# Graph network layer: edge sums, node MLP, normalization and gated update

A Trainium2 kernel in raw Bass, and a series of changes to it. Each change is traced through the code, then its result is given.

The kernel runs in stages (`prepare`, `sum_over_dst`, `node_network`, `make_tables`, `sum_over_src`, `gates`) over 49 blocks of 128 nodes, with the running features and sums kept in the SBUF tile `acc`. SP and GpSimd move data, plain and indirect, TensorE does the transposes and matmuls into PSUM, ScalarE the activations and PSUM copies, and VectorE the sums and statistics. Every stage opens its own tiles and semaphores in an `ExitStack`, and many working tiles have two or four slots that successive blocks take in rotation. Counted semaphores order the engines against each other, and the `Chain` helper makes VectorE wait for its own previous instruction. DMA semaphores count 16 per transfer, and slots are refilled only after a wait that covers their last use.

## The inputs

The reference program's inputs, by name, type and shape:

~~~text
x: float32 [6250, 256]
src: int32 [206250]
dst: int32 [206250]
edge_attr_64: float32 [206250, 64]
edge_weight: float32 [206250]
edge_weight_n2: float32 [206250]
L0_gnn_eps: float32 []
L0_gnn_ee_w1: float32 [64, 256]
L0_gnn_ee_b1: float32 [256]
L0_gnn_ee_w2: float32 [256, 256]
L0_gnn_ee_b2: float32 [256]
L0_gnn_w1: float32 [256, 1024]
L0_gnn_b1: float32 [1024]
L0_gnn_g1: float32 [1024]
L0_gnn_be1: float32 [1024]
L0_gnn_w2: float32 [1024, 1024]
L0_gnn_b2: float32 [1024]
L0_gnn_g2: float32 [1024]
L0_gnn_be2: float32 [1024]
L0_gnn_w3: float32 [1024, 256]
L0_gnn_b3: float32 [256]
L0_gnn_bn_g: float32 [256]
L0_gnn_bn_b: float32 [256]
L1_gnn_gamma: float32 [256]
L1_gnn_beta: float32 [256]
L1_gnn_W_in: float32 [256, 256]
L1_gnn_b_in: float32 [256]
L1_gnn_W_out: float32 [256, 256]
L1_gnn_b_out: float32 [256]
L1_gnn_W_x2i: float32 [512, 512]
L1_gnn_b_x2i: float32 [512]
L1_gnn_W_h2h: float32 [256, 512]
~~~

## The kernel

This version passes the check below. Parts that the changes do not touch are left out, as marked.

~~~python
from contextlib import ExitStack, contextmanager
import concourse.bass as bass
from concourse import mybir
P = 128
ALU = mybir.AluOpType
ACT = mybir.ActivationFunctionType
F32 = mybir.dt.float32
I32 = mybir.dt.int32
AX = mybir.AxisListType.X
NODES = 6250
EDGES = 206250
C = 256
EC = 64
H = 1024
CC = C // P
HC = H // P
NB = -(-NODES // P)
NP = NB * P
LAST = NODES - (NB - 1) * P
T = 4
GE = T * P
U = 4
NG = -(-EDGES // (GE * U)) * U
NT = NG * T
EP = NG * GE
SG = NG + NB - 1
SG = -(-SG // U) * U
STORE = 7
PAD_DMAS = 16
ST = 8
LN_EPS = 1e-5
BUCKET_SHIFT = 7
GROUP_SHIFT = 9
assert 1 << BUCKET_SHIFT == P and 1 << GROUP_SHIFT == GE
def gnn_kernel(nc, a, out):
    with ExitStack() as whole:
        def scratch(name, shape, dt):
            return nc.dram_tensor(name, shape, dt, kind="Internal").ap()
# ... lines 39 to 50 left out
        sb = lambda name, shape, dt=F32: whole.enter_context(nc.sbuf_tensor(name, shape, dt))
# ... lines 52 to 65 left out
class Chain:
    def __init__(self, engine, sem):
        self.engine, self.sem, self.before, self.steps = engine, sem, 0, 0
    def then(self, ins):
        self.steps += 1
        ins.then_inc(self.sem, 1)
        self.engine.wait_ge(self.sem, self.before + self.steps)
    @contextmanager
    def loop(self, engine, start, end, per):
        began = self.steps
        with engine.Fori(start, end) as i:
            self.before = (i - start) * per
            yield i
        assert self.steps - began == per, self.steps - began
        self.before, self.steps = 0, began + per * (end - start)
class Names:
    def __init__(self, nc, stage, stack):
        self.nc, self.stage, self.stack = nc, stage, stack
    def sb(self, name, shape, dt=F32):
        return self.stack.enter_context(self.nc.sbuf_tensor(f"{self.stage}_{name}", shape, dt))
    def ps(self, name, shape, dt=F32):
        return self.stack.enter_context(self.nc.psum_tensor(f"{self.stage}_{name}", shape, dt))
    def sem(self, name):
        return self.stack.enter_context(self.nc.semaphore(f"{self.stage}_{name}"))
def row(v):
    return v.partition_broadcast(P)
def prepare(nc, a, dram, t):
    acc, dstf, ident = t["acc"], t["dstf"], t["ident"]
    with ExitStack() as s:
# ... lines 95 to 119 left out
        QG = NG // 4
# ... lines 121 to 139 left out
        def _(sp):
# ... lines 141 to 145 left out
            sp.dma_start(eps[:], row(a["eps"])).then_inc(loaded, 16)
            sp.dma_start(acc[:, :, 0:C], a["x"].rearrange("(b p) c -> p b c", p=P)).then_inc(x_loaded, 16)
            sp.wait_ge(pad_ready, 1)
            for q in range(PAD_DMAS):
# ... lines 150 to 166 left out
        def _(pool):
            nc.gpsimd.memset(ident[:], 0.0).then_inc(ident0, 1)
            nc.gpsimd.memset(before[:], 1.0).then_inc(ident0, 1)
            nc.gpsimd.iota(kcol[:], pattern=[[1, NB]], base=0, channel_multiplier=0,
                           allow_small_or_imprecise_dtypes=True).then_inc(iotas, 1)
            nc.gpsimd.iota(gid[:], pattern=[[1, U]], base=0, channel_multiplier=U,
                           allow_small_or_imprecise_dtypes=True).then_inc(iotas, 1)
            pool.wait_ge(ident0, 2)
            nc.gpsimd.affine_select(out=ident[:], in_=ident[:], compare_op=ALU.not_equal, fill=1.0, base=0,
                                    pattern=[[-1, P]], channel_multiplier=1).then_inc(pool_done, 1)
            nc.gpsimd.affine_select(out=before[:], in_=before[:], compare_op=ALU.is_gt, fill=0.0, base=0,
                                    pattern=[[1, P]], channel_multiplier=-1).then_inc(pool_done, 1)
        @block.tensor
        def _(pe):
            pe.wait_ge(pool_done, 2)
            pe.wait_ge(ranges, 2)
            for k in range(8):
                if k >= 2:
                    pe.wait_ge(turned_read, k - 1)
                nc.tensor.transpose(ps_t[0:QG, k % 2, 0:P], lohi[:, k % 2, (k // 2) * QG:(k // 2 + 1) * QG],
                                    ident[:]).then_inc(turned, 1)
            pe.wait_ge(counted, NB)
            nc.tensor.matmul(ps_count[:, 0, 0:NB], before[:], count[:], start=True, stop=True)
            nc.tensor.matmul(ps_count[:, 1, 0:NB], ones[:], count[:], start=True, stop=True).then_inc(prefixed, 1)
        @block.scalar
        def _(act):
            act.wait_ge(loaded, 96)
            act.wait_ge(x_loaded, 16)
            act.wait_ge(xb_ready, NB)
            act.dma_start(dram["x_plus_b2"].rearrange("(b p) c -> p b c", p=P), acc[:, :, C:2 * C]).then_inc(xb_stored, 16)
            act.wait_ge(xb_stored, 16)
            for b in range(NB):
                act.wait_ge(acc_ready, b + 1)
                nc.scalar.activation(acc[:, b, C:2 * C], b1[:], ACT.Relu)
        @block.vector
        def _(v):
            steps = [0]
            def then(ins):
                steps[0] += 1
                ins.then_inc(dve, 1)
                v.wait_ge(dve, steps[0])
# ... lines 208 to 228 left out
            for k in range(8):
                v.wait_ge(turned, k + 1)
                v.tensor_reduce(lohi_r[:, k // 2, k % 2:k % 2 + 1], ps_t[0:QG, k % 2, 0:P], AX,
                                ALU.max if k % 2 else ALU.min).then_inc(turned_read, 1)
            v.wait_ge(iotas, 2)
            for k in range(NB):
# ... lines 235 to 264 left out
            for b in range(NB):
                v.tensor_tensor(acc[:, b, C:2 * C], acc[:, b, 0:C], b2[:], ALU.add).then_inc(xb_ready, 1)
            then(v.tensor_scalar(eps[:], eps[:], 1.0, None, ALU.add))
            v.wait_ge(xb_ready, NB)
            for b in range(NB):
                v.scalar_tensor_tensor(out=acc[:, b, 0:C], in0=acc[:, b, 0:C], scalar=eps[:, 0:1],
                                       in1=acc[:, b, C:2 * C], op0=ALU.mult, op1=ALU.add).then_inc(acc_ready, 1)
def sum_over_dst(nc, a, dram, t, first):
    acc, dstf, windows = t["acc"], t["dstf"], t["windows"]
    parts = 2 if first else 1
    table = dram["x_plus_b2"] if first else dram["feat_in"]
    with ExitStack() as s:
# ... lines 277 to 304 left out
        def _(sp):
            if first:
                sp.dma_start(w1[0:EC, :], a["ee_w1"]).then_inc(consts, 16)
                sp.dma_start(w1[EC:EC + 1, :], a["ee_b1"].unsqueeze(0)).then_inc(consts, 16)
            else:
                sp.dma_start(iw[:, 0:NT], a["iw"]).then_inc(consts, 16)
            def load_attr(g, u):
                sp.wait_ge(hidden_ps, g * 2 + 2)
                sp.dma_start(attr[0:EC, u, :, :], a["edge_attr"].rearrange("e (g j p) -> e g j p", j=T, p=P)
                             [:, bass.ds(g, 1), :, :].rearrange("e g j p -> e (g j p)")
                             ).then_inc(attr_loaded[u], 16)
            with sp.Fori(0, NG // U) as i:
                for u in range(U):
                    g = i * U + u
                    sp.wait_ge(group_done, g + 1)
                    sp.dma_start(index[:, u, :], a["src"][:, bass.ds(g * T, T)]).then_inc(index_loaded[u], 16)
                    if first:
                        load_attr(g, u)
            if first:
                load_attr(NG, 0)
        @block.gpsimd
        def _(pool):
            nc.gpsimd.iota(iota[:], pattern=[[1, NP]], base=0, channel_multiplier=0,
                           allow_small_or_imprecise_dtypes=True).then_inc(iota_set, 1)
            with pool.Fori(0, NG // U) as i:
                for u in range(U):
                    pool.wait_ge(index_loaded[u], i * 16 + 16)
                    pool.sem_inc(turns, 1)
                    for j in range(T):
                        pool.indirect_dma_start(
                            out=rows[:, u, j, :], out_offset=None, in_=table,
                            in_offset=bass.IndirectOffsetOnAxis(ap=index[:, u, j:j + 1], axis=0),
                        ).then_inc(gathered[u], 16)
        @block.tensor
        def _(pe):
            def edge_network(g, u, count):
                pe.wait_ge(attr_loaded[u], count * 16)
                for m in range(2):
                    pe.wait_ge(hidden_ready, g * 2 + m + 1)
                    for j in range(2):
                        mm = nc.tensor.matmul(ps_h[:, m, j, :], attr[:, u, 2 * m + j, :], w1[:],
                                              start=j == 0, stop=j == 1, skip_group_check=True)
                    mm.then_inc(hidden_ps, 1)
            def window(target, hot, u, hu):
                for part in range(parts):
# ... lines 350 to 361 left out
            with pe.Fori(0, NG // U) as i:
                for u in range(U):
# ... lines 364 to 371 left out
                    pe.wait_ge(ps_free, g + 1)
                    window(ps[:, u % 2], onehot[:, u % 2], u, u % 2).then_inc(summed, 1)
                    with pe.If(low < high):
                        with pe.Fori(low, high) as b:
# ... lines 376 to 379 left out
        def _(act):
            if first:
                act.preload_act_table(ACT.Relu)
                act.sem_inc(hidden_ready, 2)
                def relu(g, hu):
                    act.wait_ge(group_done, g + 3)
                    for m in range(2):
                        act.wait_ge(hidden_ps, g * 2 + m + 1 + 2 * U)
                        nc.scalar.activation(hidden[:, hu, 2 * m:2 * m + 2, :], ps_h[:, m, :, :],
                                             ACT.Relu).then_inc(hidden_ready, 1)
                with act.Fori(0, NG // U) as i:
                    for u in range(U):
                        relu(i * U + u, u % 2)
                relu(NG, 0)
        @block.vector
        def _(v):
# ... lines 396 to 405 left out
            def one_hots(target, g, b):
# ... lines 407 to 414 left out
                return ins
            def add(source, b):
                sums = acc[:, bass.ds(b, 1), :].rearrange("p b (k c) -> p (b k) c", k=2)[:, 0:parts, :]
                return v.tensor_tensor(sums, sums, source[:, 0:parts, 0:C], ALU.add)
# ... lines 419 to 421 left out
            with v.Fori(0, NG // U) as i:
                for u in range(U):
# ... lines 424 to 427 left out
                    one_hots(onehot[:, (u + 1) % 2], g + 1, low_next).then_inc(onehot_ready, 1)
                    v.wait_ge(summed, g + 1)
                    v.wait_ge(ps_free, g + 2)
                    add(ps[:, u % 2], low).then_inc(ps_free, 1)
                    with v.If(low < high):
                        with v.Fori(low + 1, high + 1) as b:
# ... lines 434 to 436 left out
                            v.wait_ge(summed_x, done)
                            add(ps_x, b).then_inc(added_x, 1)
                            v.wait_ge(added_x, done)
                    v.sem_inc(group_done, 1)
def node_network(nc, a, dram, t):
    acc, ident = t["acc"], t["ident"]
    with ExitStack() as s:
# ... lines 444 to 487 left out
        LOADS = 13
# ... lines 489 to 491 left out
        def _(sp):
            sp.dma_start(w_ee[:], a["ee_w2"].rearrange("(c p) n -> p c n", p=P)).then_inc(loaded, 16)
            sp.dma_start(w1[:], a["w1"].rearrange("(c p) n -> p c n", p=P)).then_inc(loaded, 16)
            sp.dma_start(bias[:, 0, :], row(a["b1"])).then_inc(loaded, 16)
            sp.dma_start(bias[:, 1, :], row(a["b2"])).then_inc(loaded, 16)
            for k, (g, be) in enumerate((("g1", "be1"), ("g2", "be2"))):
                sp.dma_start(gain[:, k, :], a[g]).then_inc(loaded, 16)
                sp.dma_start(shift[:, k, :], a[be]).then_inc(loaded, 16)
            sp.dma_start(w2[:], a["w2"].rearrange("(c p) n -> p c n", p=P)).then_inc(loaded, 16)
            sp.dma_start(w3[:], a["w3"].rearrange("(c p) n -> p c n", p=P)).then_inc(loaded, 16)
            sp.dma_start(bias3[:], row(a["b3"])).then_inc(loaded, 16)
            sp.dma_start(bn_g[:], row(a["bn_g"])).then_inc(loaded, 16)
            sp.dma_start(bn_b[:], row(a["bn_b"])).then_inc(loaded, 16)
            def load(q, k):
                sp.dma_start(index[:, k, :], dram["edge_slot"][:, bass.ds(q * ST, ST)]
                             ).then_inc(slots_loaded[k], 16)
                sp.dma_start(record[:, k, :, :].rearrange("p t w -> p (t w)"),
                             dram["edge_record"][:, bass.ds(q * (4 * ST), 4 * ST)]
                             ).then_inc(slots_loaded[k], 16)
            for k in range(2):
                load(k, k)
            with sp.Fori(1, steps // 2) as i:
                for k in range(2):
                    sp.wait_ge(scattered[k], i * (16 * ST))
                    load(i * 2 + k, k)
        @block.gpsimd
        def _(pool):
            with pool.Fori(0, steps // 2) as i:
                for k in range(2):
                    pool.wait_ge(slots_loaded[k], i * 32 + 32)
                    pool.sem_inc(turns, 1)
                    for j in range(ST):
                        pool.indirect_dma_start(
                            out=dram["sorted_record"],
                            out_offset=bass.IndirectOffsetOnAxis(ap=index[:, k, j:j + 1], axis=0),
                            in_=record[:, k, j, :], in_offset=None,
                        ).then_inc(scattered[k], 16)
            for k in range(2):
                pool.wait_ge(scattered[k], steps // 2 * 16 * ST)
        @block.tensor
        def _(pe):
            def network_input(b):
                pe.wait_ge(sums_ready, b + 1)
                for c in range(CC):
                    mm = nc.tensor.transpose(ps_t[:, 0, c * P:(c + 1) * P], sums[:, C + c * P:C + (c + 1) * P], ident[:])
                mm.then_inc(hid_turned, 1)
                pe.wait_ge(hid_copied, b + 1)
                for c in range(CC):
                    target = ps_in[:, c * P:(c + 1) * P]
                    nc.tensor.matmul(target, sums[:, c * P:(c + 1) * P], ident[:], start=c == 0, stop=False,
                                     skip_group_check=True)
                    for k in range(CC):
                        mm = nc.tensor.matmul(target, w_ee[:, k, c * P:(c + 1) * P], hid_t[:, k, :], start=False,
                                              stop=k == CC - 1, skip_group_check=True)
                mm.then_inc(in_summed, 1)
            def hidden_layer(b, layer):
                pe.wait_ge(z_read, b * 2 + layer + 1)
                if layer == 0:
                    pe.wait_ge(in_copied, b + 1)
                    chunks, w = [in_t[:, c, :] for c in range(CC)], w1
                else:
                    chunks, w = [act_t[:, 0, c, :] for c in range(HC)], w2
                for m in range(2):
                    for c, x in enumerate(chunks):
                        if layer == 1 and m == 0:
                            pe.wait_ge(act_ready, b * 2 * HC + HC // 2 + c + 2)
                        mm = nc.tensor.matmul(ps_z[:, m, :], x, w[:, c, m * 512:(m + 1) * 512], start=c == 0,
                                              stop=c == len(chunks) - 1)
                    mm.then_inc(z_summed, 1)
            def turn_hidden(b, layer):
                pe.wait_ge(z_ready, b * 2 + layer + 1)
                for m in range(2):
                    pe.wait_ge(act_ready, (b * 2 + layer) * HC + m * (HC // 2) + 1)
                    for c in range(HC // 2):
                        k = m * (HC // 2) + c
                        mm = nc.tensor.transpose(ps_a[:, m, c * P:(c + 1) * P], z[:, k * P:(k + 1) * P], ident[:])
                    mm.then_inc(z_turned, 1)
            def output_layer(b):
                pe.wait_ge(y_read, b + 1)
                for c in range(HC):
                    pe.wait_ge(act_ready, b * 2 * HC + HC + HC // 2 + c + 2)
                    mm = nc.tensor.matmul(ps_y[:, 0:C], act_t[:, 1, c, :], w3[:, c, :], start=c == 0, stop=c == HC - 1)
                mm.then_inc(y_summed, 1)
            def turn_x1(b):
                pe.wait_ge(x1_ready, b + 1)
                pe.wait_ge(x1_stored, b + 1)
                for c in range(CC):
                    mm = nc.tensor.transpose(ps_x[:, c * P:(c + 1) * P], x1[:, c * P:(c + 1) * P], ident[:])
                mm.then_inc(x1_turned, 1)
            def body(b, first=False, last=False):
                turn_hidden(b, 0)
                hidden_layer(b, 1)
                if not first:
                    turn_x1(b - 1)
                if not last:
                    network_input(b + 1)
                turn_hidden(b, 1)
                if not last:
                    hidden_layer(b + 1, 0)
                output_layer(b)
            pe.wait_ge(loaded, 16 * LOADS)
            network_input(0)
            hidden_layer(0, 0)
            body(0, first=True)
            with pe.Fori(1, NB - 1) as b:
                body(b)
            body(NB - 1, last=True)
            turn_x1(NB - 1)
        @block.scalar
        def _(act):
            act.preload_act_table(ACT.Sqrt)
            act.sem_inc(act_ready, HC // 2 + 1)
            act.sem_inc(x1_stored, 1)
            act.wait_ge(loaded, 16 * LOADS)
            def copy_sums(b):
                nc.scalar.activation(sums[:], acc[:, bass.ds(b, 1), :].rearrange("p b c -> p (b c)"),
                                     ACT.Copy).then_inc(sums_ready, 1)
            def copy_input(b):
                act.wait_ge(hid_turned, b + 1)
                nc.scalar.activation(hid_t[:].rearrange("p c n -> p (c n)"), ps_t[:, 0, 0:C], ACT.Copy
                                     ).then_inc(hid_copied, 1)
                act.wait_ge(in_summed, b + 1)
                nc.scalar.activation(in_t[:].rearrange("p c n -> p (c n)"), ps_in[:, 0:C], ACT.Copy
                                     ).then_inc(in_copied, 1)
            def activate(b, layer):
                for c in range(HC):
                    if c % (HC // 2) == 0:
                        act.wait_ge(z_turned, (b * 2 + layer) * 2 + c // (HC // 2) + 1)
                    nc.scalar.activation(act_t[:, layer, c, :],
                                         ps_a[:, c // (HC // 2), (c % (HC // 2)) * P:(c % (HC // 2) + 1) * P], ACT.Relu,
                                         bias=shift[:, layer, c:c + 1], scale=gain[:, layer, c:c + 1]
                                         ).then_inc(act_ready, 1)
            def load_x(b):
                act.dma_start(x_in[:], a["x"].rearrange("(b p) c -> p b c", p=P)[:, bass.ds(b, 1), :]
                              .rearrange("p b c -> p (b c)")).then_inc(x_loaded, 16)
            def root(number):
                act.wait_ge(var_ready, number + 1)
                nc.scalar.activation(std[:], mv[:, 1:2], ACT.Sqrt, bias=eps[:, 0:1]).then_inc(std_ready, 1)
            def store_x1(b):
                act.wait_ge(x1_turned, b + 1)
                nc.scalar.activation(acc[:, bass.ds(b, 1), C:2 * C].rearrange("p b c -> p (b c)"), ps_x[:, 0:C],
                                     ACT.Copy).then_inc(x1_stored, 1)
            def body(b, first=False, last=False):
                activate(b, 0)
                if not last:
                    act.wait_ge(in_summed, b + 1)
                    copy_sums(b + 1)
                if not first:
                    root(b * 4 - 1)
                    root(b * 4)
                    store_x1(b - 1)
                    load_x(b)
                if not last:
                    copy_input(b + 1)
                root(b * 4 + 1)
                activate(b, 1)
                if not last:
                    root(b * 4 + 2)
            load_x(0)
            copy_sums(0)
            copy_input(0)
            act.wait_ge(eps_set, 1)
            root(0)
            body(0, first=True)
            with act.Fori(1, NB - 1) as b:
                body(b)
            body(NB - 1, last=True)
            root(NB * 4 - 2)
            root(NB * 4 - 1)
            store_x1(NB - 1)
        @block.vector
        def _(v):
            chain = Chain(v, dve)
            v.sem_inc(z_read, 1)
            v.sem_inc(y_read, 1)
            v.memset(eps[:], LN_EPS).then_inc(eps_set, 1)
            v.wait_ge(loaded, 16 * LOADS)
            def normed(out_, in_, number):
                halves = -(-in_.shape[1] // 512)
                w = in_.shape[1] // halves
                for m in range(halves):
                    ins = v.bn_stats(stats[:, m, :], in_[:, m * w:(m + 1) * w])
                chain.then(ins)
                v.sem_inc(turns_v, 1)
                chain.then(v.bn_aggr(mv[:], stats[:, 0:halves, :].rearrange("p m s -> p (m s)")))
                v.sem_inc(var_ready, 1)
                v.wait_ge(std_ready, number + 1)
                chain.then(v.reciprocal(rstd[:], std[:]))
                return v.tensor_scalar(out_, in_, mv[:, 0:1], rstd[:, 0:1], ALU.subtract, ALU.mult)
            def hidden(b, layer):
                number = b * 2 + layer
                for m in range(2):
                    v.wait_ge(z_summed, number * 2 + m + 1)
                    ins = v.tensor_tensor(z[:, m * 512:(m + 1) * 512], ps_z[:, m, :],
                                          bias[:, layer, m * 512:(m + 1) * 512], ALU.add)
                ins.then_inc(z_read, 1)
                v.wait_ge(z_read, number + 2)
                normed(z[:], z[:], b * 4 + 1 if layer else b * 4 - 2 if not isinstance(b, int) or b else 0
                       ).then_inc(z_ready, 1)
            def output(b, last):
                v.wait_ge(y_summed, b + 1)
                v.tensor_tensor(y[:], ps_y[:, 0:C], bias3[:], ALU.add).then_inc(y_read, 1)
                v.wait_ge(y_read, b + 2)
                v.wait_ge(x_loaded, b * 16 + 16)
                chain.then(v.tensor_tensor(y[:], y[:], x_in[:], ALU.add))
                at = b * 4 + 3 - last
                chain.then(normed(y[:], y[:], at))
                chain.then(v.tensor_tensor(y[:], y[:], bn_g[:], ALU.mult))
                chain.then(v.tensor_tensor(y[:], y[:], bn_b[:], ALU.add))
                chain.then(v.scalar_tensor_tensor(out=y[:], in0=y[:], scalar=0.0, in1=x_in[:], op0=ALU.max, op1=ALU.add))
                normed(x1[:], y[:], at + 1).then_inc(x1_ready, 1)
                v.wait_ge(x1_ready, b + 1)
                v.tensor_copy(acc[:, bass.ds(b, 1), 0:C].rearrange("p b c -> p (b c)"), x1[:])
            def body(b, last=False):
                hidden(b, 1)
                if not last:
                    hidden(b + 1, 0)
                output(b, last)
            hidden(0, 0)
            body(0)
            with chain.loop(v, 1, NB - 1, 17) as b:
                body(b)
            body(NB - 1, last=True)
def make_tables(nc, a, dram, t):
    acc = t["acc"]
    with ExitStack() as s:
        n = Names(nc, "tab", s)
        w_io = n.sb("w_io", [P, CC, 2 * C])
        bias = n.sb("bias", [P, 2 * C])
        gamma, beta = n.sb("gamma", [P, CC]), n.sb("beta", [P, CC])
        stats = n.sb("stats", [P, CC, NB, 6])
        mv = n.sb("mv", [P, CC, 2])
        scale, shift = n.sb("scale", [P, CC]), n.sb("shift", [P, CC])
        h_t = n.sb("h_t", [P, 2, CC, P])
        feat = n.sb("feat", [P, 2, 2 * C])
        ps = n.ps("ps", [P, 2, 2 * C])
        loaded, x1_saved, dve, stats_done = n.sem("loaded"), n.sem("x1_saved"), n.sem("dve"), n.sem("stats_done")
        h_ready, summed, feat_ready = n.sem("h_ready"), n.sem("summed"), n.sem("feat_ready")
        var_ready, std_ready = n.sem("var_ready"), n.sem("std_ready")
        stored = [n.sem("stored0"), n.sem("stored1")]
        block = s.enter_context(nc.Block())
        LD = 6
        def blocks(eng, body):
            body(0, 0, 0)
            body(1, 1, 0)
            with eng.Fori(1, NB // 2) as i:
                for k in range(2):
                    body(i * 2 + k, k, i)
            body(NB - 1, 0, NB // 2)
        @block.sync
        def _(sp):
            sp.dma_start(w_io[:, :, 0:C], a["W_in"].rearrange("(c p) n -> p c n", p=P)).then_inc(loaded, 16)
            sp.dma_start(w_io[:, :, C:2 * C], a["W_out"].rearrange("(c p) n -> p c n", p=P)).then_inc(loaded, 16)
            sp.dma_start(bias[:, 0:C], row(a["b_in"])).then_inc(loaded, 16)
            sp.dma_start(bias[:, C:2 * C], row(a["b_out"])).then_inc(loaded, 16)
            sp.dma_start(gamma[:], a["gamma"]).then_inc(loaded, 16)
            sp.dma_start(beta[:], a["beta"]).then_inc(loaded, 16)
            sp.dma_start(dram["x1"].rearrange("p (b c) -> p b c", c=C), acc[:, :, 0:C]).then_inc(x1_saved, 16)
            def store(b, k, i):
                sp.wait_ge(h_ready, b + 1)
                sp.dma_start(dram["hT"][:, bass.ds(b * C, C)], h_t[:, k].rearrange("p c n -> p (c n)")
                             ).then_inc(stored[k], 16)
                sp.wait_ge(feat_ready, b + 1)
                for part, name in enumerate(("feat_in", "feat_out")):
                    sp.dma_start(dram[name].rearrange("(b p) c -> p b c", p=P)[:, bass.ds(b, 1), :]
                                 .rearrange("p b c -> p (b c)"), feat[:, k, part * C:(part + 1) * C]
                                 ).then_inc(stored[k], 16)
            blocks(sp, store)
            sp.wait_ge(stored[0], (NB // 2 + 1) * 48)
            sp.wait_ge(stored[1], NB // 2 * 48)
            sp.wait_ge(x1_saved, 16)
        @block.tensor
        def _(pe):
            pe.wait_ge(loaded, 16 * LD)
            def multiply(b, k, i):
                pe.wait_ge(h_ready, b + 1)
                for c in range(CC):
                    mm = nc.tensor.matmul(ps[:, k, :], h_t[:, k, c, :], w_io[:, c, :], start=c == 0, stop=c == CC - 1)
                mm.then_inc(summed, 1)
            blocks(pe, multiply)
        @block.scalar
        def _(act):
            act.wait_ge(var_ready, 1)
            nc.scalar.activation(shift[:], scale[:], ACT.Sqrt).then_inc(std_ready, 1)
        @block.vector
        def _(v):
            chain = Chain(v, dve)
            with v.Fori(0, NB - 1) as b:
                for c in range(CC):
                    v.bn_stats(stats[:, c, bass.ds(b, 1), :].rearrange("p b s -> p (b s)"),
                               acc[:, bass.ds(b, 1), C + c * P:C + (c + 1) * P].rearrange("p b c -> p (b c)")
                               ).then_inc(stats_done, 1)
            for c in range(CC):
                v.bn_stats(stats[:, c, NB - 1, :], acc[:, NB - 1, C + c * P:C + c * P + LAST]).then_inc(stats_done, 1)
            v.wait_ge(stats_done, CC * NB)
            v.wait_ge(loaded, 16 * LD)
            for c in range(CC):
                ins = v.bn_aggr(mv[:, c, :], stats[:, c, :, :].rearrange("p b s -> p (b s)"))
            chain.then(ins)
# ... lines 791 to 797 left out
            def table(b, k, i):
                if not isinstance(i, int) or i:
                    v.wait_ge(stored[k], i * 48)
                for c in range(CC):
                    ins = v.tensor_scalar(h_t[:, k, c, :],
                                          acc[:, bass.ds(b, 1), C + c * P:C + (c + 1) * P].rearrange("p b c -> p (b c)"),
                                          scale[:, c:c + 1], shift[:, c:c + 1], ALU.mult, ALU.add)
                ins.then_inc(h_ready, 1)
                v.wait_ge(summed, b + 1)
                v.tensor_tensor(feat[:, k, :], ps[:, k, :], bias[:], ALU.add).then_inc(feat_ready, 1)
            blocks(v, table)
            v.wait_ge(x1_saved, 16)
            v.wait_ge(feat_ready, NB)
            v.memset(acc[:].rearrange("p b c -> p (b c)"), 0.0)
def sum_over_src(nc, a, dram, t):
    acc, bucket = t["acc"], t["sorted_bucket"]
    with ExitStack() as s:
# ... lines 815 to 828 left out
        def _(sp):
            def load(g, u, source):
                sp.wait_ge(group_done, g + 1)
                sp.dma_start(record[:, u].rearrange("p j w -> p (j w)"),
                             records[:, bass.ds(source, 1), :].rearrange("p g w -> p (g w)")).then_inc(loaded[u], 16)
            with sp.Fori(0, SG // U) as i:
                for u in range(U):
                    load(i * U + u, u, i * U + u)
            load(SG, 0, 0)
            sp.wait_ge(loaded[0], (SG // U + 1) * 16)
        @block.gpsimd
        def _(pool):
            nc.gpsimd.iota(iota[:], pattern=[[1, NP]], base=0, channel_multiplier=0,
                           allow_small_or_imprecise_dtypes=True).then_inc(iota_set, 1)
            with pool.Fori(0, SG // U) as i:
                for u in range(U):
                    pool.wait_ge(loaded[u], i * 16 + 16)
                    pool.sem_inc(turns, 1)
                    for j in range(T):
                        pool.indirect_dma_start(
                            out=rows[:, u, j, :], out_offset=None, in_=dram["feat_out"],
                            in_offset=bass.IndirectOffsetOnAxis(ap=record[:, u, j, 0:1].bitcast(I32), axis=0),
                        ).then_inc(gathered[u], 16)
        @block.tensor
        def _(pe):
            with pe.Fori(0, SG // U) as i:
                for u in range(U):
                    g = i * U + u
                    pe.wait_ge(gathered[u], i * 16 * T + 16 * T)
                    pe.wait_ge(onehot_ready, g + 1)
                    pe.wait_ge(ps_free, g + 1)
                    for j in range(T):
                        mm = nc.tensor.matmul(ps[:, u % 2, 0:C], onehot[:, u % 2, j, :], rows[:, u, j, :],
                                              start=j == 0, stop=j == T - 1)
                    mm.then_inc(summed, 1)
        @block.vector
        def _(v):
            v.sem_inc(group_done, U)
            v.sem_inc(ps_free, 2)
            def one_hots(g, u, count):
                v.wait_ge(loaded[u], count * 16)
                b = v.value_load(bucket[0:1, bass.ds(g, 1)], min_val=0, max_val=NB - 1)
                for j in range(T):
                    ins = v.tensor_scalar(onehot[:, u % 2, j, :], iota[:, bass.ds(b * P, P)], record[:, u, j, 1:2],
                                          record[:, u, j, 2:3], ALU.is_equal, ALU.mult)
                ins.then_inc(onehot_ready, 1)
            v.wait_ge(iota_set, 1)
            one_hots(0, 0, 1)
            with v.Fori(0, SG // U) as i:
                for u in range(U):
                    g = i * U + u
                    one_hots(g + 1, (u + 1) % U, i + 1 + (u + 1) // U)
                    b = v.value_load(bucket[0:1, bass.ds(g, 1)], min_val=0, max_val=NB - 1)
                    v.wait_ge(summed, g + 1)
                    v.wait_ge(ps_free, g + 2)
                    sums = acc[:, bass.ds(b, 1), C:2 * C].rearrange("p b c -> p (b c)")
                    v.tensor_tensor(sums, sums, ps[:, u % 2, 0:C], ALU.add).then_inc(ps_free, 1)
                    v.sem_inc(group_done, 1)
def gates(nc, a, dram, t, out):
    acc, ident = t["acc"], t["ident"]
    KC = 2 * CC
    with ExitStack() as s:
        n = Names(nc, "gate", s)
        w_x = n.sb("w_x", [P, KC, 2 * C])
        w_h = n.sb("w_h", [P, CC, 2 * C])
        bias = n.sb("bias", [P, 2 * C])
        x1 = n.sb("x1", [P, 2, C])
        h_t = n.sb("h_t", [P, 2, CC, P])
        sums = n.sb("sums", [P, 2, 2 * C])
        sums_t = n.sb("sums_t", [P, 2, KC, P])
        pre = n.sb("pre", [P, 2, 2 * C])
        gate = n.sb("gate", [P, 2, 2 * C])
        y = n.sb("y", [P, C])
        stats, mv_b, mv = n.sb("stats", [P, 6]), n.sb("mv_b", [P, 2]), n.sb("mv", [P, NB, 2])
        var, std, rstd = n.sb("var", [P, NB]), n.sb("std", [P, NB]), n.sb("rstd", [P, NB])
        ps_t = n.ps("ps_t", [P, 2, 512])
        ps_h = n.ps("ps_h", [P, 2, 512])
        ps_g = n.ps("ps_g", [P, 2, 512])
        loaded = n.sem("loaded")
        in_loaded = [n.sem("in_loaded0"), n.sem("in_loaded1")]
        stored = n.sem("stored")
        var_ready, std_ready = n.sem("var_ready"), n.sem("std_ready")
        sums_ready, turned, sums_t_ready = n.sem("sums_ready"), n.sem("turned"), n.sem("sums_t_ready")
        summed, pre_ready, gates_ready = n.sem("summed"), n.sem("pre_ready"), n.sem("gates_ready")
        turns, turns_v = n.sem("turns"), n.sem("turns_v")
        mixed, done, dve = n.sem("mixed"), n.sem("done"), n.sem("dve")
        block = s.enter_context(nc.Block())
        def blocks(eng, body, chain=None):
            body(0, 0, 0)
            body(1, 1, 0)
            with chain.loop(eng, 1, NB // 2, 12) if chain else eng.Fori(1, NB // 2) as i:
                for k in range(2):
                    body(i * 2 + k, k, i)
            body(NB - 1, 0, NB // 2)
        @block.sync
        def _(sp):
            sp.dma_start(w_x[:], a["W_x2i"].rearrange("(c p) n -> p c n", p=P)).then_inc(loaded, 16)
            sp.dma_start(w_h[:], a["W_h2h"].rearrange("(c p) n -> p c n", p=P)).then_inc(loaded, 16)
            sp.dma_start(bias[:], row(a["b_x2i"])).then_inc(loaded, 16)
            def load(b, k, i):
                sp.wait_ge(mixed, b + 1)
                sp.dma_start(x1[:, k, :], dram["x1"][:, bass.ds(b * C, C)]).then_inc(in_loaded[k], 16)
                sp.dma_start(h_t[:, k].rearrange("p c n -> p (c n)"), dram["hT"][:, bass.ds(b * C, C)]
                             ).then_inc(in_loaded[k], 16)
            blocks(sp, load)
            rows = out.rearrange("(b p) c -> p b c", p=P)
            for b in range(0, NB, STORE):
                m = min(STORE, NB - b)
                sp.wait_ge(done, b + m)
                sp.dma_start(rows[:, b:b + m, :], acc[:, b:b + m, C:2 * C]).then_inc(stored, 16)
            sp.wait_ge(stored, -(-NB // STORE) * 16)
        @block.tensor
        def _(pe):
            pe.wait_ge(loaded, 48)
            def multiply(b, k, i):
                pe.wait_ge(sums_ready, b + 1)
                pe.wait_ge(mixed, b + 1)
                for c in range(KC):
                    mm = nc.tensor.transpose(ps_t[:, k, c * P:(c + 1) * P], sums[:, k, c * P:(c + 1) * P], ident[:])
                mm.then_inc(turned, 1)
                pe.wait_ge(in_loaded[k], i * 32 + 32)
                for c in range(CC):
                    nc.tensor.transpose(ps_h[:, k, c * P:(c + 1) * P], h_t[:, k, c, :], ident[:])
                for c in range(CC):
                    nc.tensor.matmul(ps_g[:, k, :], h_t[:, k, c, :], w_h[:, c, :], start=c == 0, stop=False)
                pe.wait_ge(sums_t_ready, b + 1)
                for c in range(KC):
                    mm = nc.tensor.matmul(ps_g[:, k, :], sums_t[:, k, c, :], w_x[:, c, :], start=False, stop=c == KC - 1)
                mm.then_inc(summed, 1)
            blocks(pe, multiply)
        @block.scalar
        def _(act):
            act.preload_act_table(ACT.Sigmoid)
            def copy_sums(b, k):
                act.wait_ge(mixed, b + 1)
                nc.scalar.activation(sums[:, k, :], acc[:, bass.ds(b, 1), :].rearrange("p b c -> p (b c)"), ACT.Copy
                                     ).then_inc(sums_ready, 1)
                act.wait_ge(turned, b + 1)
                nc.scalar.activation(sums_t[:, k].rearrange("p c n -> p (c n)"), ps_t[:, k, :], ACT.Copy
                                     ).then_inc(sums_t_ready, 1)
            def work(b, k, i):
                copy_sums(b, k)
                act.wait_ge(pre_ready, b + 1)
                nc.scalar.activation(gate[:, k, 0:C], pre[:, k, 0:C], ACT.Sigmoid)
                nc.scalar.activation(gate[:, k, C:2 * C], pre[:, k, C:2 * C], ACT.Tanh).then_inc(gates_ready, 1)
            blocks(act, work)
            act.wait_ge(var_ready, 1)
            nc.scalar.activation(std[:], var[:], ACT.Sqrt).then_inc(std_ready, 1)
        @block.vector
        def _(v):
            chain = Chain(v, dve)
            v.sem_inc(mixed, 2)
            v.wait_ge(loaded, 48)
            def mix(b, k, i):
                v.wait_ge(summed, b + 1)
                v.tensor_tensor(pre[:, k, :], ps_g[:, k, :], bias[:], ALU.add).then_inc(pre_ready, 1)
                v.wait_ge(gates_ready, b + 1)
                new = gate[:, k, C:2 * C]
                chain.then(v.tensor_tensor(y[:], ps_h[:, k, 0:C], new, ALU.subtract))
                chain.then(v.tensor_tensor(y[:], y[:], gate[:, k, 0:C], ALU.mult))
                chain.then(v.tensor_tensor(y[:], y[:], new, ALU.add))
                v.wait_ge(in_loaded[k], i * 32 + 32)
                v.tensor_tensor(y[:], y[:], x1[:, k, :], ALU.add).then_inc(mixed, 1)
                v.wait_ge(mixed, b + 3)
                chain.then(v.bn_stats(stats[:], y[:]))
                v.sem_inc(turns_v, 1)
                chain.then(v.bn_aggr(mv_b[:], stats[:]))
                v.tensor_copy(mv[:, bass.ds(b, 1), :].rearrange("p b s -> p (b s)"), mv_b[:])
                chain.then(v.tensor_copy(acc[:, bass.ds(b, 1), 0:C].rearrange("p b c -> p (b c)"), y[:]))
            blocks(v, mix, chain)
            chain.then(v.tensor_scalar(var[:], mv[:, :, 1], LN_EPS, None, ALU.add))
            v.sem_inc(var_ready, 1)
            v.wait_ge(std_ready, 1)
            chain.then(v.reciprocal(rstd[:], std[:]))
            for b in range(NB):
                v.tensor_scalar(acc[:, b, C:2 * C], acc[:, b, 0:C], mv[:, b, 0:1], rstd[:, b:b + 1], ALU.subtract,
                                ALU.mult).then_inc(done, 1)
def kernel(**inputs):
    import numpy as np
    import concourse.bacc as bacc
    from concourse.bass_utils import run_bass_kernel_spmd as run
    arrays = layout(np, inputs)
    nc = bacc.Bacc("TRN2", target_bir_lowering=False, num_devices=1)
    a = {k: nc.dram_tensor(f"in_{k}", v.shape, mybir.dt.from_np(v.dtype), kind="ExternalInput").ap()
         for k, v in arrays.items()}
    out = nc.dram_tensor("out_0", (NP, C), F32, kind="ExternalOutput").ap()
    gnn_kernel(nc, a, out)
# ... lines 1016 to 1018 left out
    def pad(v, n, fill):
        return np.concatenate([v, np.full((n - v.shape[0],) + v.shape[1:], fill, v.dtype)])
# ... lines 1021 to 1043 left out
~~~

## The check

Each version is built for the chip and then run in the instruction-level simulator with its race detector on. The run must end, and the outputs must be finite and agree with the reference within bounds. A version can fail by a data race (a PSUM bank conflict among them), a semaphore race, a deadlock, NaN or inf, wrong values, a read of memory that it has not written, or a refusal by the build. The simulator fills memory that was never written with NaN and refuses most reads of bytes that still belong to an earlier tile.

## Change 1, to the kernel above

~~~diff
--- before.py
+++ after.py
@@ -722,22 +722,24 @@
         stats = n.sb("stats", [P, CC, NB, 6])
         mv = n.sb("mv", [P, CC, 2])
         scale, shift = n.sb("scale", [P, CC]), n.sb("shift", [P, CC])
-        h_t = n.sb("h_t", [P, 2, CC, P])
-        feat = n.sb("feat", [P, 2, 2 * C])
-        ps = n.ps("ps", [P, 2, 2 * C])
+        B = 4
+        assert NB % B == 1
+        h_t = n.sb("h_t", [P, B, CC, P])
+        feat = n.sb("feat", [P, B, 2 * C])
+        ps = n.ps("ps", [P, B, 2 * C])
         loaded, x1_saved, dve, stats_done = n.sem("loaded"), n.sem("x1_saved"), n.sem("dve"), n.sem("stats_done")
         h_ready, summed, feat_ready = n.sem("h_ready"), n.sem("summed"), n.sem("feat_ready")
         var_ready, std_ready = n.sem("var_ready"), n.sem("std_ready")
-        stored = [n.sem("stored0"), n.sem("stored1")]
+        stored = [n.sem(f"stored{k}") for k in range(B)]
         block = s.enter_context(nc.Block())
         LD = 6
         def blocks(eng, body):
-            body(0, 0, 0)
-            body(1, 1, 0)
-            with eng.Fori(1, NB // 2) as i:
-                for k in range(2):
-                    body(i * 2 + k, k, i)
-            body(NB - 1, 0, NB // 2)
+            for k in range(B):
+                body(k, k, 0)
+            with eng.Fori(1, NB // B) as i:
+                for k in range(B):
+                    body(i * B + k, k, i)
+            body(NB - 1, 0, NB // B)
         @block.sync
         def _(sp):
             sp.dma_start(w_io[:, :, 0:C], a["W_in"].rearrange("(c p) n -> p c n", p=P)).then_inc(loaded, 16)
~~~

In `make_tables`, the change makes `h_t`, `feat`, `ps` and the `stored` semaphores four deep instead of two and has `blocks` rotate through four slots. Two things are to be checked: whether `table` rewrites slot `k` of `h_t` and `feat` only after that slot's previous stores have landed, and whether the closing waits on `stored` ask for counts that the stores to those slots reach.

`table` waits `v.wait_ge(stored[k], i * 48)` before it writes `h_t[:, k]` or `feat[:, k]`. One `store` adds 16 for `h_t` and 16 for each half of `feat`, 48 per visit. Block `i * B + k` is the visit to slot `k` that has exactly `i` visits before it, so the wait asks for all of their stores and the rewrite is safe.

`NB` is 49. Slot 0 is visited once in the opening loop, eleven times in `eng.Fori(1, NB // B)` and once by `body(NB - 1, 0, NB // B)`: 13 visits, 13 × 48 = 624. The closing line is still `sp.wait_ge(stored[0], (NB // 2 + 1) * 48)`, which asks for 25 × 48 = 1200.

All 13 stores stand ahead of that wait on SP's queue, and no other line adds to `stored[0]`. The count stops at 624 and SP parks there for good. The wait on `stored[1]` is also out of reach, 576 against 1152, but SP meets slot 0's first. The stage never closes, so the run cannot end.

Verdict: it deadlocks.

Result: the version deadlocked.

~~~text
DeadlockException: Deadlock detected!
simulate(): machine quiescent with 5 timeline(s) still parked — deadlock:
  The program has branches, so an instruction said to be still to come may never run.
  Core 0: SP is stuck at I-2745 (EventSemaphore, just after kernel.py:758): tab_stored0 (Sem183) is 624 and must be >= 1200. Everything found on this core that adds to it has run; SP I-2742 (DMACopy, kernel.py:758) is the last in program order.
  Core 0: PE is stuck at I-2979 (EventSemaphore, just after kernel.py:771): barrier_Pool_Activation_PE_DVE_SP_release (Sem97) is 0 and must be >= 1. PL I-2986 (EventSemaphore, just before kernel.py:327) would add 4, but comes 1 instruction after I-2985, where PL is stuck; 3 more instructions would add to it.
[cut]
~~~

## Change 2, to the kernel above

~~~diff
--- before.py
+++ after.py
@@ -564,8 +564,8 @@
                     pe.wait_ge(act_ready, (b * 2 + layer) * HC + m * (HC // 2) + 1)
                     for c in range(HC // 2):
                         k = m * (HC // 2) + c
-                        mm = nc.tensor.transpose(ps_a[:, m, c * P:(c + 1) * P], z[:, k * P:(k + 1) * P], ident[:])
-                    mm.then_inc(z_turned, 1)
+                        nc.tensor.transpose(ps_a[:, m, c * P:(c + 1) * P], z[:, k * P:(k + 1) * P],
+                                            ident[:]).then_inc(z_turned, 1)
             def output_layer(b):
                 pe.wait_ge(y_read, b + 1)
                 for c in range(HC):
@@ -615,8 +615,7 @@
                                      ).then_inc(in_copied, 1)
             def activate(b, layer):
                 for c in range(HC):
-                    if c % (HC // 2) == 0:
-                        act.wait_ge(z_turned, (b * 2 + layer) * 2 + c // (HC // 2) + 1)
+                    act.wait_ge(z_turned, (b * 2 + layer) * HC + c + 1)
                     nc.scalar.activation(act_t[:, layer, c, :],
                                          ps_a[:, c // (HC // 2), (c % (HC // 2)) * P:(c % (HC // 2) + 1) * P], ACT.Relu,
                                          bias=shift[:, layer, c:c + 1], scale=gain[:, layer, c:c + 1]
@@ -899,14 +898,14 @@
         pre = n.sb("pre", [P, 2, 2 * C])
         gate = n.sb("gate", [P, 2, 2 * C])
         y = n.sb("y", [P, C])
-        stats, mv_b, mv = n.sb("stats", [P, 6]), n.sb("mv_b", [P, 2]), n.sb("mv", [P, NB, 2])
+        stats, mv = n.sb("stats", [P, 6]), n.sb("mv", [P, NB, 2])
         var, std, rstd = n.sb("var", [P, NB]), n.sb("std", [P, NB]), n.sb("rstd", [P, NB])
         ps_t = n.ps("ps_t", [P, 2, 512])
         ps_h = n.ps("ps_h", [P, 2, 512])
         ps_g = n.ps("ps_g", [P, 2, 512])
         loaded = n.sem("loaded")
         in_loaded = [n.sem("in_loaded0"), n.sem("in_loaded1")]
-        stored = n.sem("stored")
+        stored, normed = n.sem("stored"), n.sem("normed")
         var_ready, std_ready = n.sem("var_ready"), n.sem("std_ready")
         sums_ready, turned, sums_t_ready = n.sem("sums_ready"), n.sem("turned"), n.sem("sums_t_ready")
         summed, pre_ready, gates_ready = n.sem("summed"), n.sem("pre_ready"), n.sem("gates_ready")
@@ -916,7 +915,7 @@
         def blocks(eng, body, chain=None):
             body(0, 0, 0)
             body(1, 1, 0)
-            with chain.loop(eng, 1, NB // 2, 12) if chain else eng.Fori(1, NB // 2) as i:
+            with chain.loop(eng, 1, NB // 2, 8) if chain else eng.Fori(1, NB // 2) as i:
                 for k in range(2):
                     body(i * 2 + k, k, i)
             body(NB - 1, 0, NB // 2)
@@ -988,13 +987,13 @@
                 chain.then(v.tensor_tensor(y[:], y[:], gate[:, k, 0:C], ALU.mult))
                 chain.then(v.tensor_tensor(y[:], y[:], new, ALU.add))
                 v.wait_ge(in_loaded[k], i * 32 + 32)
-                v.tensor_tensor(y[:], y[:], x1[:, k, :], ALU.add).then_inc(mixed, 1)
+                kept = acc[:, bass.ds(b, 1), 0:C].rearrange("p b c -> p (b c)")
+                v.tensor_tensor(kept, y[:], x1[:, k, :], ALU.add).then_inc(mixed, 1)
                 v.wait_ge(mixed, b + 3)
-                chain.then(v.bn_stats(stats[:], y[:]))
+                chain.then(v.bn_stats(stats[:], kept))
                 v.sem_inc(turns_v, 1)
-                chain.then(v.bn_aggr(mv_b[:], stats[:]))
-                v.tensor_copy(mv[:, bass.ds(b, 1), :].rearrange("p b s -> p (b s)"), mv_b[:])
-                chain.then(v.tensor_copy(acc[:, bass.ds(b, 1), 0:C].rearrange("p b c -> p (b c)"), y[:]))
+                v.bn_aggr(mv[:, bass.ds(b, 1), :].rearrange("p b s -> p (b s)"), stats[:]).then_inc(normed, 1)
+                v.wait_ge(normed, b + 1)
             blocks(v, mix, chain)
             chain.then(v.tensor_scalar(var[:], mv[:, :, 1], LN_EPS, None, ALU.add))
             v.sem_inc(var_ready, 1)
~~~

The change signals `z_turned` after each transpose so that `activate` waits chunk by chunk, and `gates` writes each mixed block and its statistics straight into `acc` and `mv`. Two things are to be checked: whether ScalarE's reads of `ps_a` stay clear of TensorE's transposes into the same PSUM bank, and whether `acc[:, b, 0:C]` is overwritten only after `copy_sums` has read it.

In `turn_hidden`, four transposes write `ps_a[:, m, c * P:(c + 1) * P]` for `c` from 0 to 3. Together they fill 4 × 128 fp32 = 2048 bytes, the size of one PSUM bank, on all 128 partitions. TensorE's only waits are ahead of each group of four; none stands between the transposes of a group. Each transpose now adds 1 to `z_turned`.

For block 0, layer 0, `activate` waits for `z_turned` at 0 * HC + 0 + 1 = 1. The first transpose meets it. ScalarE then reads `ps_a[:, 0, 0:P]` while TensorE is free to write chunks 1 to 3 beside it in that bank, and nothing orders the two. The Trainium skill's page "PSUM — Partial Sum Buffer" counts two engines on one bank and quadrant as a collision, even on disjoint columns. Waiting by chunk protects the bytes and leaves the bank exposed.

The other place holds: `mix` writes `kept` after `v.wait_ge(summed, b + 1)`, and `multiply` reaches that count only after waiting for `sums_ready` at `b + 1`, which `copy_sums` signals once it has read the block.

Verdict: it fails with a data race.

Result: the version failed with a data race.

~~~text
PsumBankConflict: PSUM bank conflict (core 0): Activation READ(net_ps_a) and the earlier PE WRITE(net_ps_a) both use PSUM bank 3, partitions 0-31, and nothing orders them: the earlier instruction is PE instruction #5262 and engine Activation is only synchronized with PE instructions through #5259. Two engines may not access one 2048-byte PSUM bank within the same 32-partition quadrant at the same time, reads included and whether or not their bytes overlap (here partitions 0-127 on PE and 0-127 on Activation): the bank is one single-ported RAM per partition and the hardware does not arbitrate. On trn2 the NEFF runs to completion and NRT reports TRAINIUM_NC_ERROR_TYPE_PSUM_COLLISION (NRT_EXEC_COMPLETED_WITH_ERR, code 1004), a colliding read can return corrupted data and a colliding Activation or DVE write is mostly dropped; measured for every pairing of a PE write, an Activation read or write and a DVE read or write in one block, clean across quadrants and across banks. Order the two with a semaphore wait, or put them on different banks. (neuron-cc's scheduler fences such pairs, in a pass concourse does not run; Tile serializes the accesses to each PSUM bank.)
[cut]
~~~

## Change 3, to the kernel above

~~~diff
--- before.py
+++ after.py
@@ -899,14 +899,14 @@
         pre = n.sb("pre", [P, 2, 2 * C])
         gate = n.sb("gate", [P, 2, 2 * C])
         y = n.sb("y", [P, C])
-        stats, mv_b, mv = n.sb("stats", [P, 6]), n.sb("mv_b", [P, 2]), n.sb("mv", [P, NB, 2])
+        stats, mv = n.sb("stats", [P, 6]), n.sb("mv", [P, NB, 2])
         var, std, rstd = n.sb("var", [P, NB]), n.sb("std", [P, NB]), n.sb("rstd", [P, NB])
         ps_t = n.ps("ps_t", [P, 2, 512])
         ps_h = n.ps("ps_h", [P, 2, 512])
         ps_g = n.ps("ps_g", [P, 2, 512])
         loaded = n.sem("loaded")
         in_loaded = [n.sem("in_loaded0"), n.sem("in_loaded1")]
-        stored = n.sem("stored")
+        stored, normed = n.sem("stored"), n.sem("normed")
         var_ready, std_ready = n.sem("var_ready"), n.sem("std_ready")
         sums_ready, turned, sums_t_ready = n.sem("sums_ready"), n.sem("turned"), n.sem("sums_t_ready")
         summed, pre_ready, gates_ready = n.sem("summed"), n.sem("pre_ready"), n.sem("gates_ready")
@@ -916,7 +916,7 @@
         def blocks(eng, body, chain=None):
             body(0, 0, 0)
             body(1, 1, 0)
-            with chain.loop(eng, 1, NB // 2, 12) if chain else eng.Fori(1, NB // 2) as i:
+            with chain.loop(eng, 1, NB // 2, 8) if chain else eng.Fori(1, NB // 2) as i:
                 for k in range(2):
                     body(i * 2 + k, k, i)
             body(NB - 1, 0, NB // 2)
@@ -988,13 +988,13 @@
                 chain.then(v.tensor_tensor(y[:], y[:], gate[:, k, 0:C], ALU.mult))
                 chain.then(v.tensor_tensor(y[:], y[:], new, ALU.add))
                 v.wait_ge(in_loaded[k], i * 32 + 32)
-                v.tensor_tensor(y[:], y[:], x1[:, k, :], ALU.add).then_inc(mixed, 1)
+                kept = acc[:, bass.ds(b, 1), 0:C].rearrange("p b c -> p (b c)")
+                v.tensor_tensor(kept, y[:], x1[:, k, :], ALU.add).then_inc(mixed, 1)
                 v.wait_ge(mixed, b + 3)
-                chain.then(v.bn_stats(stats[:], y[:]))
+                chain.then(v.bn_stats(stats[:], kept))
                 v.sem_inc(turns_v, 1)
-                chain.then(v.bn_aggr(mv_b[:], stats[:]))
-                v.tensor_copy(mv[:, bass.ds(b, 1), :].rearrange("p b s -> p (b s)"), mv_b[:])
-                chain.then(v.tensor_copy(acc[:, bass.ds(b, 1), 0:C].rearrange("p b c -> p (b c)"), y[:]))
+                v.bn_aggr(mv[:, bass.ds(b, 1), :].rearrange("p b s -> p (b s)"), stats[:]).then_inc(normed, 1)
+                v.wait_ge(normed, b + 1)
             blocks(v, mix, chain)
             chain.then(v.tensor_scalar(var[:], mv[:, :, 1], LN_EPS, None, ALU.add))
             v.sem_inc(var_ready, 1)
~~~

In `gates`, the change writes each mixed block straight into `acc` and `bn_aggr` straight into `mv`, dropping two copies and adding the semaphore `normed`. Two things are to be checked: whether `acc[:, b, 0:C]` is overwritten only after `copy_sums` has read that block, and whether the `chain` count of 8 together with `normed` orders every use of `y`, `stats` and `mv`.

`copy_sums` reads `acc[:, b, :]` into `sums` and signals `sums_ready`. `multiply` starts with `pe.wait_ge(sums_ready, b + 1)` and ends by raising `summed` to `b + 1`. `mix` opens with `v.wait_ge(summed, b + 1)`, and its write to `kept` comes after that, so block `b` has been read before it is overwritten. ScalarE's later reads are of other blocks.

`mix` now calls `chain.then` four times: three on `y` and one for `bn_stats`. Two blocks per trip give 8, which the `assert` in `loop` requires; the total is 49 × 4 = 196. The last reader of `y` is the add into `kept`. It raises `mixed`, which starts at 2, to `b + 3`, and `v.wait_ge(mixed, b + 3)` follows, so `bn_stats` sees `kept` finished and the next block may rewrite `y`.

`bn_stats` is waited for through the chain before `bn_aggr` reads `stats`. `bn_aggr` raises `normed` from 0 by one per block, and `v.wait_ge(normed, b + 1)` holds back the next `bn_stats`. After block 48, all 49 slices of `mv` are complete when `var` reads them.

Verdict: it passes the check.

Result: the version passed the check.

## Change 4, to the kernel above

~~~diff
--- before.py
+++ after.py
@@ -960,17 +960,20 @@
         def _(act):
             act.preload_act_table(ACT.Sigmoid)
             def copy_sums(b, k):
-                act.wait_ge(mixed, b + 1)
+                if not isinstance(b, int) or b > 1:
+                    act.wait_ge(summed, b - 1)
                 nc.scalar.activation(sums[:, k, :], acc[:, bass.ds(b, 1), :].rearrange("p b c -> p (b c)"), ACT.Copy
                                      ).then_inc(sums_ready, 1)
                 act.wait_ge(turned, b + 1)
                 nc.scalar.activation(sums_t[:, k].rearrange("p c n -> p (c n)"), ps_t[:, k, :], ACT.Copy
                                      ).then_inc(sums_t_ready, 1)
             def work(b, k, i):
-                copy_sums(b, k)
+                if not isinstance(b, int) or b < NB - 1:
+                    copy_sums(b + 1, 1 - k)
                 act.wait_ge(pre_ready, b + 1)
                 nc.scalar.activation(gate[:, k, 0:C], pre[:, k, 0:C], ACT.Sigmoid)
                 nc.scalar.activation(gate[:, k, C:2 * C], pre[:, k, C:2 * C], ACT.Tanh).then_inc(gates_ready, 1)
+            copy_sums(0, 0)
             blocks(act, work)
             act.wait_ge(var_ready, 1)
             nc.scalar.activation(std[:], var[:], ACT.Sqrt).then_inc(std_ready, 1)
~~~

In `gates`, ScalarE now runs `copy_sums` one block ahead of the gate activations, and its wait on `mixed` becomes a wait on `summed`. Two things are to be checked: whether `summed` at `b - 1` means that TensorE has finished reading the slots of `sums` and `sums_t` being rewritten, and whether the early wait on `turned` can always be met given that `multiply` waits on `mixed`.

Block `b` uses slot `b % 2`, and `work(b, k, i)` passes `1 - k` for `b + 1`. `copy_sums(b, k)` therefore rewrites what block `b - 2` used. `multiply` raises `summed` to `b - 1` on the last matmul of block `b - 2`, after that block's transposes of `sums` and matmuls on `sums_t`. The Trainium skill's page "TensorE: Matmul & The Clock Gate" says matmuls complete in program order, so both slots are free then. Blocks 0 and 1 skip the wait because their slots are fresh.

`turned` at `b + 1` needs `multiply(b)` to pass `mixed` at `b + 1`. `mixed` starts at 2, so this asks that `mix(b - 2)` has signalled. That step needs `gates_ready` at `b - 1`, which ScalarE issued in `work(b - 2)`, before the early copy inside `work(b - 1)`. `multiply(b - 1)` needs `sums_t_ready` at `b`, supplied by `copy_sums(b - 1)`, which also runs before `work(b - 1)`. No circle forms.

`gate[:, k]` stays ordered without the old wait: `pre_ready` at `b + 1` comes from VectorE after it has finished mixing block `b - 2`.

Verdict: it passes the check.

Result: the version passed the check.
